# A change to a kernel

A Trainium2 kernel in raw Bass. Each change is traced through the code before it is run; then its result is given, and at the end why.

## The inputs

From the reference program:

~~~python
kernel_name = 'mk_cond_seq_d1_seqx_r2_4bd396'
~~~

The reference program's inputs, by name, type and shape:

~~~text
x: float32 [8, 1024, 512]
cond_1024: float32 [8, 512]
L0_cond_Wqkv: float32 [512, 1536]
L0_cond_Wproj: float32 [512, 512]
L0_cond_bproj: float32 [512]
L0_cond_W1: float32 [512, 2048]
L0_cond_b1: float32 [2048]
L0_cond_W2: float32 [2048, 512]
L0_cond_b2: float32 [512]
L0_cond_g1: float32 [512]
L0_cond_be1: float32 [512]
L0_cond_g2: float32 [512]
L0_cond_be2: float32 [512]
L0_cond_Wada: float32 [512, 3072]
L0_cond_bada: float32 [3072]
~~~

## The kernel

This version passes the check below. Parts that the changes do not touch are left out, as marked.

~~~python
from contextlib import ExitStack
import concourse.bass as bass
from concourse import mybir
ALU = mybir.AluOpType
ACT = mybir.ActivationFunctionType
AX_X = mybir.AxisListType.X
F32 = mybir.dt.float32
F32R = mybir.dt.float32r
BF16 = mybir.dt.bfloat16
P = 128
EPS = 1e-5
MASKED = -1e30
# ... lines 13 to 16 left out
NCH = 20
SLOTS = NCH // 2
BODY_STEPS = 2 * NCH
BODY_SLOTS = 2 * SLOTS
ERING = 8
SRING = 2
XB = 512
NXR = XB // P
AHEAD = 3
A_TURNS = 4
A_NQK, A_NV = 8, 4
A_ITEMS = A_NQK + A_NV
A_MM = 12
A_SHARES = ((6, 0, 6), (2, 8, 2), (6, 0, 6), (1, 5, 1, 5), (2, 8, 2), (5, 1, 5, 1)) * 2
A_STORE_LAG = 2
LATE_END, HIGH_LATE, LOW_LATE, STORE_LATE = 5, 2, 3, 4
Q, K = 0, 1
HIGH = (1, 0)
LOW = (0, 1)
QK_RING = 4
# ... lines 37 to 57 left out
INVERT_AT, INVERT_FIRST_AT = {5: (0,), 7: (1,), 14: (2,), 15: (3,)}, {6: (0,), 7: (1,), 14: (2,), 15: (3,)}
PROJECT_AT = (4, 5)
RESIDUAL_AT = (5, 6)
STATS_AT, RSTD_AT, NORM_AT, TURN2_AT, MODULATE2_AT, REST_AT = 7, 8, 9, {9: (0,), 10: (1,), 11: (2,), 12: (3,)}, 12, 15
ROWS_HI_AT, ROWS_LO_AT = 13, 14
TURN2_SECOND_AT, SOONER = {9: (0, 1), 10: (2,), 11: (3,)}, 1
FINISH_AT = OUT_LAG - 1
FIRST_LOAD_AT, FIRST_GATES_AT, FIRST_RELOAD_AT = 12, 20, 30
FIRST_PROJECT_AT, FIRST_RSTD_AT, FIRST_MODULATE_AT = (25, 26), 28, 37
FIRST_HIDDEN = 2
LAST_OUT = ((13, 0), (14, 0), (13, 1), (15, 0), (14, 1), (15, 1))
W2_SHIFT, W2_EARLY, W2_EARLY_AT = 4, 2, 36
PIECE_BODY = 13
PIECE_AT = {7: 0, 15: 1, 23: 2, 31: 3}
PIECE_LOW_LAG = 2
SMALL = sum(-(-n // 8) * 8 for n in (128, 64, 64, 32, 24, 8, 4, 4, 32, 64, 32, 128))
def score_chunks():
    out = []
    for quarter in reversed(range(4)):
        for kt in range(2 * quarter + 2):
            q0 = max(QUART * quarter, P * kt)
            out.append((quarter, kt, q0, QUART * (quarter + 1) - q0))
    return out
MAXES = (
    (((4, 0, 0, 512),), None),
    (((5, 0, 0, 512),), None),
    (((6, 0, 0, 512),), None),
    (((0, 0, 0, 128), (2, 0, 0, 384)), slice(0, 4, 3)),
    (((1, 0, 0, 256), (5, 1, 512, 256)), slice(1, 4, 2)),
    (((7, 1, 512, 512),), slice(3, 4)),
    (((3, 0, 0, 512),), slice(3, 4)),
    (((4, 1, 512, 128), (6, 1, 512, 384)), slice(0, 4, 3)),
    (((7, 0, 0, 512),), None),
)
NMX = len(MAXES)
MASKED_PIECES = [n for n, (_, diag) in enumerate(MAXES) if diag is not None]
def placed(chunks):
    return [(*chunk, sum(c[3] for c in chunks[:n])) for n, chunk in enumerate(chunks)]
CHUNKS = score_chunks()
# ... lines 97 to 103 stand in the diff
    groups = SUM_GROUPS[with_a]
    n = next(n for n, g in enumerate(groups) if i in g)
    last = groups[n - SRING][-1]
    return (h * len(groups) + n) % SRING, groups[n], last if n >= SRING else last - SLOTS
SUMS_END = {with_a: [g[-1] for g in groups] for with_a, groups in SUM_GROUPS.items()}
assert all({groups[-2][-1], groups[-1][-1]} <= set(DIAG_SLOTS) and groups[-1] == (9,) for groups in SUM_GROUPS.values())
LAST_SLOT = {CHUNKS[2 * i][0]: i for i in DIAG_SLOTS}
assert len(CHUNKS) == NCH and SLOTS % SRING == 0
assert sorted((qt, part) for chunks, _ in MAXES for qt, part, _, _ in chunks) == \
    [(qt, part) for qt in range(8) for part in range(1 + qt // 4)]
def item_at(s):
    for n, shares in enumerate(A_SHARES):
        if s < len(shares):
            return n, sum(shares[:s]), sum(shares[:s + 1])
        s -= len(shares)
    return None
def item_ended(s):
    at = item_at(s) if s >= 0 else None
    return at[0] if at and at[2] == A_MM and at[1] < A_MM else None
def mod_place(n, half):
    return (32 * (2 * n + half), 0, 0) if n < 2 else (32 * (n - 2), 1, 256 * half)
def wait(eng, sem, value):
    if isinstance(value, int) and value <= 0:
        return
    eng.wait_ge(sem, value)
def build(nc, x, cond, Wqkv, Wproj, bproj, W1, b1, W2, b2, g1, be1, g2, be2, Wada, bada, out):
    B, T, D = x.shape
    H, HD = 16, 32
    F = W1.shape[1]
    KT = D // P
    FT = F // P
    ROWS = B * T
    QK3 = 3 * D
    SCALE = float(HD) ** -0.5
    IPB = H // GH
    NIT = B * IPB
# ... lines 140 to 152 left out
    with ExitStack() as keep:
        sems = {}
        def sem(name):
            if name not in sems:
                sems[name] = keep.enter_context(nc.semaphore(name))
            return sems[name]
        def sb(stack, name, shape, dt=F32):
            return stack.enter_context(nc.sbuf_tensor(name, shape, dt))
        def sb_full_low(stack, name, shape):
            with nc.sbuf_tensor(name + "_full", shape, F32) as full:
                pass
            return full, sb(stack, name + "_l", shape, F32R)
# ... lines 165 to 177 left out
        qk_hl = sb(att, "qk_hl", [P, QK_RING, 2, XB])
        vout = sb(att, "vout", [P, V_RING, D])
        with nc.sbuf_tensor("wada", [P, 6, KT, D], F32) as wada:
# ... lines 181 to 253 left out
        qk_stored = [sem(f"qk_stored{s}") for s in range(QK_RING)]
        v_stored = [sem(f"v_stored{s}") for s in range(V_RING)]
        o_stored = [sem(f"o_stored{s}") for s in range(2)]
        A_NLO = A_NQK
# ... lines 258 to 267 left out
        def mod_turned(n, k):
            at = mod_place(n, k // 2)[0]
            return psS[:, at // 32, k * B:(k + 1) * B]
# ... lines 271 to 278 left out
        def normalised(ia):
            return xn_first if isinstance(ia, int) and ia <= AHEAD else xin[:]
        def modulated(ia, k):
            return normalised(ia).rearrange("p r (k c) -> p k r c", k=KT)[:, k]
        def ended(u, s, with_a, after_a):
            if s >= 0:
                return (u + AHEAD, item_ended(s)) if with_a and item_ended(s) is not None else None
            return (u - 1 + AHEAD, item_ended(s + BODY_STEPS)) if after_a and item_ended(s + BODY_STEPS) is not None \
                else None
        def formed(u, s, lag, late, with_a, after_a):
            if (s - late) % NCH == LATE_END:
                return ended(u, s - late, with_a, after_a)
            return ended(u, s - lag, with_a, after_a) if (s - lag) % NCH != LATE_END else None
        def item_bank(n, alone):
            return n % 2 if alone and n <= TURN_AFTER_ALONE[0] else 1
        def turn_bank(ia, k, alone):
            return 1 if not alone else 0 if ia > 0 else k % 2
        def key_cols(kt, par):
            c = P * kt + (T if kt < 2 and par else 0)
            return slice(c, c + P)
        block = keep.enter_context(nc.Block())
        @block.sync
        def _(sp):
            sp.dma_start(csb[:], cond).then_inc(sem("cond_loaded"), 16)
            for n in range(2):
                sp.dma_start(wada[:, n], wa_v[:, :, n * D:(n + 1) * D]).then_inc(sem(f"wada_loaded{n}"), 16)
            def load_x(ia, r):
                if r == 0:
                    if isinstance(ia, int) and ia <= AHEAD + 1:
                        wait(sp, sem("xn_ready"), ia)
                    else:
                        sp.wait_ge(sem("xm_lo"), ia * KT)
                    past(sp, "sp")
                sp.dma_start(xin[:, r], x_rows[bass.ds(ia * XB + r * P, P)]).then_inc(sem(f"x_loaded{r}"), 16)
            for r in range(NXR):
                load_x(0, r)
            for c in range(3):
                sp.dma_start(wqkv[:, :, c * D:(c + 1) * D], wq_v[:, :, c * D:(c + 1) * D])\
                  .then_inc(sem(f"wqkv_loaded{c}"), 16)
            for r in range(NXR):
                load_x(1, r)
            for n in range(2, 6):
                sp.dma_start(wada[:, n], wa_v[:, :, n * D:(n + 1) * D]).then_inc(sem(f"wada_loaded{n}"), 16)
            def store_gates():
                for n in (2, 5):
                    at, part, _ = mod_place(n, 0)
                    sp.wait_ge(sem("mod_ready"), n + 3)
# ... lines 326 to 332 stand in the diff
            def o_store(u, it, n):
                i = u * 2 + it
                b, hg = i // IPB, i % IPB
                sp.wait_ge(sem("o_copied"), i * 4 + n + 1)
                past(sp, "sp")
                cols = bass.ds(b * T + QUART * (3 - n), QUART)
                sp.dma_start(o_dram[bass.ds(hg * P, P), cols], o_sb[:, n % 2, 0:QUART]).then_inc(o_stored[n % 2], 16)
                sp.dma_start(s_dram[bass.ds(hg * GH, GH), cols], o_sb[0:P:HD, n % 2, QUART:2 * QUART])\
                  .then_inc(o_stored[n % 2], 16)
            def load_rows(u, ahead, p, kind, tile, cols, done):
                b, hg = group(u, ahead)
                src = qk_dram[kind, hg].rearrange("(j c) s r -> j c s r", j=GH) if isinstance(u, int) else \
                    qk_dram[kind, bass.ds(hg, 1)].rearrange("a (j c) s r -> (a j) c s r", j=GH)
                src = src[:, :, :, bass.ds(b * T + QUART * p, QUART)]
                sp.dma_start(tile[0:2 * HD, :, cols].bitcast(F32), src.rearrange("j c s r -> (c s) j r"))\
                  .then_inc(done[p], 16)
                sp.dma_start(tile[2 * HD:3 * HD, :, cols].bitcast(F32),
                             src[:, :, HIGH[kind]].rearrange("j c r -> c j r")).then_inc(done[p], 16)
            def load_k(u, ahead, p):
                wait(sp, sem("scores_ready"),
                     u * (2 * BODY_STEPS) + (ahead - 1) * (2 * NCH) + (4 * (LAST_SLOT[p] + 1) if p else 0))
                past(sp, "sp")
                c = QUART * p if p or ahead % 2 == 0 else T
                load_rows(u, ahead, p, K, kst, slice(c, c + QUART), k_loaded)
            def load_q(u, ahead, p):
                wait(sp, sem("scores_ready"), u * (2 * BODY_STEPS) + (ahead - 1) * (2 * NCH) + 4 * (LAST_SLOT[p] + 1))
                past(sp, "sp")
                c = QUART * (p % 2)
                load_rows(u, ahead, p, Q, qst[:, p // 2], slice(c, c + QUART), q_loaded)
            def load_max(u, ahead):
                b, hg = group(u, ahead)
                if isinstance(u, int) and u == 0 and ahead < 2:
                    own = {2 * hg + kind: 2 + 1 for kind in (Q, K)}
                else:
                    own = dict.fromkeys(range(QK_RING), (b + 1) * (2 * A_NQK // QK_RING))
                for s, stores in own.items():
# ... lines 369 to 372 left out
                for tile, kind in ((kmx, K), (qmx, Q)):
                    src = qk_dram[kind, hg, :, HIGH[kind]] if isinstance(u, int) else \
                        qk_dram[kind, bass.ds(hg, 1), :, HIGH[kind]].rearrange("a p r -> (a p) r")
                    sp.dma_start(tile[:, ahead % 2, :].bitcast(F32), src[:, bass.ds(b * T, T)])\
                      .then_inc(max_loaded[ahead % 2], 16)
            def load_v(u, ahead):
# ... lines 379 to 382 left out
                wait(sp, sem("pv_done"), u * BODY_SLOTS + (ahead - 1) * SLOTS)
# ... lines 384 to 386 left out
            for n in range(A_NQK):
# ... lines 388 to 393 left out
            for n in range(A_NQK):
# ... lines 395 to 411 left out
            for n in range(2, A_NQK):
# ... lines 413 to 422 left out
            def load_gate(dst, m, u, done):
                b = u // IPB
                src = mod_dram[m, b] if isinstance(u, int) else \
# ... lines 426 to 435 left out
            def load_gate2(u, par):
                wait(sp, sem("y_added"), 2 * (u - 1) if not isinstance(u, int) or u > 0 else 0)
# ... lines 438 to 454 left out
            def load_first_gates():
                for n in range(QK_RING):
                    sp.wait_ge(qk_stored[n], NXB * A_NQK // QK_RING * 16)
# ... lines 458 to 464 left out
            def load_piece(u, q):
                n = (u - PIECE_BODY) * 4 + q
                sp.wait_ge(sem("a_formed"), NXB * A_ITEMS)
                if isinstance(u, int) and u == NU - 1:
# ... lines 469 to 474 left out
            def body(u, with_a, with_ln, after_a, pieces):
                last = isinstance(u, int) and u == NU - 1
                for s in range(BODY_STEPS):
# ... lines 478 to 492 left out
                    if r in O_STORE_AT:
                        back, n = O_STORE_AT[r]
                        if not (isinstance(u, int) and u == 0 and h < back):
                            o_store(u, h - back, n)
                    item = formed(u, s, A_STORE_LAG, STORE_LATE, with_a, after_a)
                    if item and item[1] < A_NQK:
                        a_store(*item)
# ... lines 500 to 519 left out
            sp.wait_ge(sem("pv_done"), NIT * SLOTS)
# ... lines 521 to 544 left out
        def _(pe):
# ... lines 546 to 551 left out
            def modulation(first, end):
# ... lines 553 to 556 left out
                for k in range(KT):
                    for n, half in jobs:
                        at, part, c = mod_place(n, half or 0)
                        cols = slice(0, D) if half is None else slice(256 * half, 256 * (half + 1))
                        w = cols.stop - cols.start
                        mm = pe.matmul(psT[at:at + B, part, c:c + w], sT[:, k, :], wada[:, n, k, cols],
                                       start=(k == 0), stop=(k == KT - 1), skip_group_check=True)
                mm.then_inc(sem("mod_formed"), 1)
            def mod_turn(shift, scale, ready):
                pe.wait_ge(sem("mod_ready"), ready)
                for n in (shift, scale):
                    for k in range(KT):
                        at, part, first = mod_place(n, k // 2)
                        mm = pe.transpose(mod_turned(n, k), mod[at:at + B, part, first + k % 2 * P:first + (k % 2 + 1) * P],
                                          ident[at:at + B, at:at + B])
# ... lines 572 to 574 left out
            def a_turn(ia, k, alone):
# ... lines 576 to 578 left out
                if not alone:
                    pe.wait_ge(sem("a_copied"), (ia - 1) * A_ITEMS + TURN_AFTER[k])
                elif ia > 0 and k == 0:
                    pe.wait_ge(sem("a_copied"), (ia - 1) * A_ITEMS + TURN_AFTER_ALONE[0])
# ... lines 583 to 589 left out
            def a_item(ia, n, first, end, alone, turns):
                bank = item_bank(n, alone)
                if first == 0:
# ... lines 593 to 596 left out
                    elif alone and n == 1:
                        pe.wait_ge(sem("a_copied"), ia * A_ITEMS)
                    elif alone and n <= TURN_AFTER_ALONE[0]:
                        pe.wait_ge(sem("a_copied"), ia * A_ITEMS + n - 1)
                    elif turns and n in TURN_AFTER:
                        pe.wait_ge(sem("a_modulated"), (ia + 1) * A_TURNS + TURN_AFTER.index(n) + 1)
                    else:
                        pe.wait_ge(sem("a_copied"), ia * A_ITEMS + n)
                for q in range(first, end):
# ... lines 606 to 609 left out
                    if n < A_NQK:
# ... lines 611 to 613 left out
                    else:
                        m = n - A_NQK
                        a, w = ((xm_h, wqkv_h), (xm_h, wqkv_l), (xm_l, wqkv_h))[q % 3]
                        mm = pe.matmul(psA[:, bank, :], a[:, k, m * P:(m + 1) * P], w[:, k, 2 * D:3 * D], **ends)
                    if n == A_ITEMS - 1 and q % 3 == 2 and k < KT - 1:
# ... lines 619 to 621 left out
            def max_item(u, ahead, n, masks):
# ... lines 623 to 634 left out
                if masks and diag is not None:
                    for h in range(GH):
                        at = psS[:, h].rearrange("p (j c) -> p j c", c=P)[:, diag]
                        mm = pe.matmul(at, ident_b[:], mask_b[:].to_broadcast([P, len(chunks) if diag.step else 1, P]),
# ... lines 639 to 661 left out
            def added_sums(u, t, with_a):
                h, i = divmod(t, SLOTS)
                place, slots, _ = sum_place(h, i, with_a)
                pe.wait_ge(sem("added"), (u * 2 + h) * SLOTS + i + 1)
# ... lines 666 to 671 left out
            def values(u, t):
                if t < 0:
                    u, t = u - 1, t + BODY_SLOTS
                h, i = divmod(t, SLOTS)
# ... lines 676 to 694 left out
            def diagonal_sums(u, t):
# ... lines 696 to 698 left out
                h, i = divmod(t, SLOTS)
                it = u * 2 + h
                if i in DIAG_SLOTS:
# ... lines 702 to 707 left out
                    pe.wait_ge(sem("added"), it * SLOTS + i + 1)
# ... lines 709 to 715 left out
            def project(u, par, r):
                if isinstance(u, int) and u == 0 and r == 0:
# ... lines 718 to 720 left out
                wait(pe, sem("gated"), NR * (u - 1) + r + 1 if not isinstance(u, int) or u > 0 else 0)
# ... lines 722 to 728 left out
            def body(u, with_a, with_ln):
                last = isinstance(u, int) and u == NU - 1
                for s in range(BODY_STEPS):
# ... lines 732 to 737 left out
                    sums = slot and s // 2 >= 2 and (s // 2 - 2) % SLOTS in [i for i in SUMS_END[with_a] if i not in DIAG_SLOTS]
# ... lines 739 to 747 left out
                    at = item_at(s) if with_a else None
                    late = s % 2 == 1 and at is not None and at[1] == 0
                    if at and not late:
                        a_item(u + AHEAD, *at, False, with_ln)
# ... lines 752 to 765 left out
                    if late:
                        a_item(u + AHEAD, *at, False, with_ln)
# ... lines 768 to 771 left out
            for ia in range(AHEAD):
                for n in range(A_ITEMS):
                    if ia == 0 and n < 2:
                        pe.wait_ge(sem("wqkv_lo"), n + 1)
                    if ia == 0 and n == A_NQK:
# ... lines 777 to 800 left out
            def hidden(u, par, m):
                if m == 0:
                    pe.wait_ge(sem("rows_lo"), u + 1)
                if isinstance(u, int) and u == 0 and m == 0:
                    pe.wait_ge(sem("exp_done"), NU * BODY_STEPS * 2)
                if isinstance(u, int) and u == 0 and m == 2:
# ... lines 807 to 815 left out
            def mlp_rows(u, m, r):
                if m == 0:
                    wait(pe, sem("gated2"), 2 * u - 1 + r if not isinstance(u, int) or u > 0 else 0)
# ... lines 819 to 823 left out
            def mlp_out(u, m):
                if isinstance(u, int) and u == 0 and m % 2 == 0:
# ... lines 826 to 830 left out
            def rows(u, par, prepare):
                for m in range(FT):
                    if not (isinstance(u, int) and u == 0 and m < FIRST_HIDDEN):
# ... lines 834 to 839 left out
                    elif not (isinstance(u, int) and u == 0):
# ... lines 841 to 852 left out
            for m, r in LAST_OUT:
                pe.wait_ge(sem("h_lo"), (NA - 1) * FT + m + 1)
                mm = mlp_rows(NA - 1, m, r)
                if m == FT - 1:
                    mm.then_inc(sem("last_done"), 1)
        @block.scalar
        def _(act):
            def load_bada(n, half):
                at, part, c = mod_place(n, half or 0)
                cols = slice(n * D, (n + 1) * D) if half is None else slice(n * D + 256 * half, n * D + 256 * (half + 1))
                act.dma_start(bada_sb[at:at + B, part, c:c + cols.stop - cols.start], bada[cols].partition_broadcast(B))\
                   .then_inc(sem(f"bada_loaded{part}"), 16)
            for n in range(2):
                for half in range(2):
                    load_bada(n, half)
            for n, v in enumerate((g1, be1, g2, be2)):
                act.dma_start(gb[:, n], v).then_inc(sem("small_loaded"), 16)
            act.wait_ge(sem("cond_turned"), 1)
            act.activation(silu[:, 0], psA[:, 0, 0:KT * B], ACT.Exp, scale=-1.0).then_inc(sem("cond_exp"), 1)
            act.dma_start(b1c[:], b1).then_inc(sem("small_loaded"), 16)
            for n in range(2, 6):
                load_bada(n, None)
            def a_modulate(ia, k, alone):
                b = ia // 2
                act.wait_ge(sem("a_turned"), ia * A_TURNS + k + 1)
                ca, cb = (coef[:, w, b, k:k + 1] if isinstance(ia, int) else
                          coef[:, w, bass.ds(b, 1), k] for w in (0, 1))
                act.activation(modulated(ia, k), psA[:, turn_bank(ia, k, alone), :].rearrange("p (r c) -> p r c", c=P),
                               ACT.Identity, scale=ca, bias=cb).then_inc(sem("a_modulated"), 1)
            def a_copy(ia, n, alone):
                if n < A_NQK:
                    wait(act, qk_stored[n % QK_RING], (ia * (A_NQK // QK_RING) + n // QK_RING) * 16)
                    dst, src = qk_hl[:, n % QK_RING, LOW[n % 2]], psA[:, item_bank(n, alone), :]
                else:
                    m = n - A_NQK
                    wait(act, v_stored[m % V_RING], (ia * (A_NV // V_RING) + m // V_RING) * 16)
# ... lines 889 to 894 stand in the diff
                if s % 2 == 0:
                    wait(act, sem("pv_done"), u * BODY_SLOTS + s // 2 - 2)
                    wait(act, sem("added"), u * BODY_SLOTS + s // 2 - 3)
                for hp in range(2):
                    act.wait_ge(sem("scores_ready"), (u * BODY_STEPS + s) * 2 + hp + 1)
                    act.activation(e[:, s % ERING, 2 * hp:2 * hp + 2, 0:w], score_bank(s, hp, with_a)[:, :, 0:w],
                                   ACT.Exp, scale=SCALE).then_inc(sem("exp_done"), 1)
            def o_copy(u, it, n):
                i = u * 2 + it
                wait(act, o_stored[n % 2], i * 64 + n // 2 * 32)
                act.wait_ge(sem("pv_done"), i * SLOTS + LAST_SLOT[3 - n] + 1)
                act.activation(o_sb[:, n % 2, :], psO, ACT.Copy).then_inc(sem("o_copied"), 1)
            def piece_high(u, q):
                n = (u - PIECE_BODY) * 4 + q
                act.wait_ge(sem(f"w1p_loaded{q}"), (u - PIECE_BODY + 1) * 16)
                act.activation(wa_h[:, bass.ds(n, 1)], wa[:, bass.ds(n, 1)], ACT.Copy)\
                   .then_inc(sem("w1p_hi"), 1)
            def v_store(ia, n):
                m = n - A_NQK
                act.wait_ge(sem("a_copied"), ia * A_ITEMS + n + 1)
                past(act, "act")
                act.dma_start(v_dram[bass.ds(ia * XB + m * P, P)], vout[:, m]).then_inc(v_stored[m], 16)
            def place_max(u, ahead, half):
                wait(act, sem("scores_ready"),
                     u * (2 * BODY_STEPS) + (ahead - 1) * (2 * NCH) + 4 * (LAST_SLOT[2 * half] + 1))
                act.wait_ge(sem("m_turned"), u * 2 + ahead + 1)
                past(act, "act")
                act.dma_start(qst[96:97, half].rearrange("a j q -> a (j q)").bitcast(F32),
                              m_row[16 * half:16 * half + 16, :].bitcast(F32)).then_inc(m_loaded[half], 16)
            def modulate2(u, par):
                b = u // IPB
                act.wait_ge(sem("turned2"), 4 * u + 4)
                for k in range(KT):
                    ca, cb = (coef[:, w, b, k:k + 1] if isinstance(u, int) else
                              coef[:, w, bass.ds(b, 1), k] for w in (2, 3))
                    a = act.activation(a_full[par][:, k, :], a_full[par][:, k, :], ACT.Identity, scale=ca, bias=cb)
                a.then_inc(sem("y2_done"), 1)
            def w2_high(n):
                if n == 0:
                    act.wait_ge(sem("pv_done"), NIT * SLOTS - 2)
                    act.wait_ge(sem("added"), NIT * SLOTS - 2)
                if n == W2_EARLY:
                    act.wait_ge(sem("added"), NIT * SLOTS)
                act.wait_ge(sem(f"w2_loaded{n}"), 16)
                act.activation(w2_piece(w2_h, n), w2_piece(w2_full, n), ACT.Copy).then_inc(sem("w2_hi"), 1)
            def body(u, with_a, with_ln, after_a, pieces):
                last = isinstance(u, int) and u == NU - 1
                for s in range(BODY_STEPS):
                    h, r = divmod(s, NCH)
                    if r in O_COPY_AT:
                        back, n = O_COPY_AT[r]
                        if not (isinstance(u, int) and u == 0 and h < back):
                            o_copy(u, h - back, n)
                    exps(u, s, with_a)
# ... lines 949 to 954 stand in the diff
                        a_copy(u + AHEAD, item_ended(s), False)
                    if with_ln and s in TURN_AT:
                        a_modulate(u + AHEAD + 1, TURN_AT.index(s), False)
                    if s in PIECE_AT and PIECE_AT[s] < pieces:
                        piece_high(u, PIECE_AT[s])
                    if last and s == FIRST_MODULATE_AT:
                        act.wait_ge(sem("small_loaded"), 5 * 16)
                        modulate2(0, 0)
            def wqkv_high(c):
# ... lines 964 to 973 stand in the diff
                a_modulate(0, k, True)
            for c in (1, 2):
                wqkv_high(c)
            for ia in range(AHEAD):
# ... lines 978 to 984 stand in the diff
                        a_modulate(ia + 1, TURN_AFTER_ALONE.index(n), True)
                    if (ia, n) == PLACE_ALONE_AT:
                        place_max(0, 0, 1)
                v_store(ia, A_ITEMS - 1)
            act.wait_ge(sem("masks_ready"), 1)
            act.activation(mask_b[:], mask_q[:, 0], ACT.Copy).then_inc(sem("products_ready"), 1)
            act.wait_ge(sem("ident_ready"), 1)
            act.activation(ident_b[:], ident[:], ACT.Copy).then_inc(sem("products_ready"), 1)
            body(0, True, True, False, 0)
            for u in range(1, NU - AHEAD - 1):
                body(u, True, True, True, 0)
            body(NU - AHEAD - 1, True, False, True, 0)
            body(NU - AHEAD, False, False, True, 4)
            body(NU - 2, False, False, False, 4)
            body(NU - 1, False, False, False, 2)
            o_copy(NU - 1, 1, 2)
            act.preload_act_table(ACT.Gelu)
            w2_high(0)
            o_copy(NU - 1, 1, 3)
            def gelu(u, m):
                wait(act, sem("mlp_done"), u * FT + m - 3)
                act.wait_ge(sem("hidden_ready"), u * FT + m + 1)
                act.activation(h_full[:, m % 4, :], psH[:, m % 4, 0:RA], ACT.Gelu, bias=b1c[:, m:m + 1])\
                   .then_inc(sem("gelu_done"), 1)
            def rows(u, par, prepare):
                for m in range(FT):
                    if isinstance(u, int) and u == 0 and m % 2 == 1 and m + 1 < FT:
                        w2_high((m + 1) // 2)
                    gelu(u, m)
                    if prepare and m == MODULATE2_AT - (SOONER if isinstance(u, int) and u == 0 else 0):
                        modulate2(u + 1, 1 - par)
            for par in range(2):
                rows(par, par, True)
            with act.Fori(1, NA // 2 - 1) as uu:
                for par in range(2):
# ... lines 1020 to 1023 left out
        def _(dve):
# ... lines 1025 to 1032 left out
            def wqkv_low(c):
                dve.wait_ge(sem("wqkv_hi"), c + 1)
                cols = slice(c * D, (c + 1) * D)
                dve.tensor_tensor(wqkv_l[:, :, cols], wqkv[:, :, cols], wqkv_h[:, :, cols].bitcast(F32),
                                  ALU.subtract).then_inc(sem("wqkv_lo"), 1)
            def modulation(part, w):
                dve.wait_ge(sem(f"bada_loaded{part}"), 4 * 16)
                dve.wait_ge(sem("mod_formed"), part + 1)
                for at in range(0, P, 32):
                    dve.tensor_tensor(mod[at:at + B, part, 0:w], psT[at:at + B, part, 0:w], bada_sb[at:at + B, part, 0:w],
# ... lines 1043 to 1052 left out
                       .then_inc(sem("coef_ready"), 1)
            def ln_stats(ia, r):
                dve.wait_ge(sem(f"x_loaded{r}"), 16 * (ia + 1))
                dve.bn_stats(stats[:, r], xin[:, r]).then_inc(sem("ln_stats"), 1)
            def ln_aggregate(ia):
                for r in range(NXR):
                    dve.wait_ge(sem("ln_stats"), ia * NXR + r + 1)
                    past(dve, "dve")
                    dve.bn_aggr(aggr[:, r], stats[:, r]).then_inc(sem("ln_aggr"), 1)
                dve.wait_ge(sem("ln_aggr"), ia * NXR + NXR)
                dve.tensor_scalar_add(veps[:], aggr[:, :, 1], EPS).then_inc(sem("ln_veps"), 1)
            def normalise(ia, r):
                dve.wait_ge(sem("ln_rstd"), ia + 1)
                if isinstance(ia, int) and 0 < ia <= AHEAD:
                    dve.wait_ge(sem("xm_lo"), ia * KT)
                a = dve.tensor_scalar(normalised(ia)[:, r], xin[:, r], aggr[:, r, 0:1], rstd[:, r:r + 1],
                                      ALU.subtract, ALU.mult)
                if r == NXR - 1:
                    a.then_inc(sem("xn_ready"), 1)
            def layer_norm(ia):
                for r in range(NXR):
                    ln_stats(ia, r)
                ln_aggregate(ia)
                if ia == 0:
                    modulation(0, 256)
                for r in range(NXR):
                    normalise(ia, r)
            def a_split(ia, k):
                dve.wait_ge(sem("a_modulated"), ia * A_TURNS + k + 1)
                if not (isinstance(ia, int) and ia == 0):
                    past(dve, "dve")
                    if k < KT - 1:
                        dve.wait_ge(sem("xm_freed"), (ia - 1) * (KT - 1) + k + 1)
                    else:
                        dve.wait_ge(sem("a_formed"), ia * A_ITEMS)
                high, low = (t[:, k].rearrange("p (r c) -> p r c", c=P) for t in (xm_h, xm_l))
# ... lines 1089 to 1100 stand in the diff
                if n == 0:
                    wait(dve, sem("max_joined"), i)
                dve.wait_ge(sem("max_formed"), i * NMX + n + 1)
                if masks and diag is not None:
                    at = psS[:].rearrange("p h (j c) -> p h j c", c=P)[:, :, diag]
                    dve.tensor_tensor(at, at, mask_q[:].to_broadcast([P, GH, len(chunks), P]), ALU.add)\
                       .then_inc(sem("max_masked"), 1)
                    dve.wait_ge(sem("max_masked"), i * len(MASKED_PIECES) + MASKED_PIECES.index(n) + 1)
                for qt, part, _, w, col in placed(chunks):
                    reduce = dve.tensor_reduce(mx[:, part, :, qt], psS[:, :, col:col + w], AX_X, ALU.max)
                reduce.then_inc(sem("max_reduced"), 1)
            def max_join(u, ahead):
                i = u * 2 + ahead
                dve.wait_ge(sem("max_reduced"), i * NMX + NMX)
                first, second = (mx[:, part].rearrange("p h (s t) -> p s h t", s=2) for part in range(2))
                dve.tensor_tensor(mxc[:], first, second, ALU.max).then_inc(sem("max_joined"), 1)
            def max_row(u, ahead):
                i = u * 2 + ahead
                for s in range(2):
                    wait(dve, m_loaded[s], i * 16)
                dve.wait_ge(sem("max_turned"), i + 1)
                dve.tensor_copy(m_row[:], psS[0:GH * KTN, 0, 0:P]).then_inc(sem("m_turned"), 1)
            def body(u, with_a, with_ln, after_a):
                last = isinstance(u, int) and u == NU - 1
                for s in range(BODY_STEPS):
                    h, r = divmod(s, NCH)
                    if r == JOIN_AT and not (last and h == 1):
                        max_join(u, h + 1)
                    if r == MAX_TURN_AT and not (last and h == 1):
                        max_row(u, h + 1)
                    if with_a and s == SPLIT_LAST_AT and not (isinstance(u, int) and u == 0):
                        a_split(u + AHEAD, KT - 1)
                    if with_ln and s in SPLIT_AT:
                        a_split(u + AHEAD + 1, SPLIT_AT[s])
                    if r in MAX_AT:
# ... lines 1136 to 1144 stand in the diff
                        ln_aggregate(u + AHEAD + 1)
                    if with_ln and s in LN_NORM_AT:
                        normalise(u + AHEAD + 1, LN_NORM_AT.index(s))
            layer_norm(0)
            dve.wait_ge(sem("small_loaded"), 5 * 16)
            coefficients(0, 0, 1)
            wqkv_low(0)
            for k in range(KT):
                a_split(0, k)
            wqkv_low(1)
            dve.wait_ge(sem("mx_set"), 1)
            dve.wait_ge(sem("masks_ready"), 1)
            for ia in range(AHEAD):
                for n in range(A_ITEMS):
                    if (ia, n) in MAX_ALONE_AT:
                        max_item(0, *MAX_ALONE_AT[ia, n], True)
                    if (ia, n) == TURN_ALONE_AT:
                        max_join(0, 0)
                        max_row(0, 0)
                    if n == 3 and ia < AHEAD - 1:
                        layer_norm(ia + 1)
                    if (ia, n) == (0, MOD_FORM_AT + 1):
                        modulation(1, D)
                    if (ia, n) == (1, 0):
                        coefficients(1, 3, 4)
                    if (ia, n) == (AHEAD - 1, 2):
                        for r in range(NXR):
                            ln_stats(AHEAD, r)
                        ln_aggregate(AHEAD)
                    if (ia, n) == (AHEAD - 1, 4):
                        for r in range(NXR):
                            normalise(AHEAD, r)
                    if n == A_ITEMS - 1:
                        for k in range(KT - 1):
                            a_split(ia + 1, k)
                a_split(ia + 1, KT - 1)
# ... lines 1181 to 1190 left out
            def attended(u, par):
                dve.wait_ge(sem("sums_inverted"), KT * (u + 1))
                wait(dve, sem("hidden_ready"), (u - 1) * FT if not isinstance(u, int) or u > 1 else 0)
                dve.tensor_tensor(a_full[par][:], oin[:, 0], oin[:, 1], ALU.mult)\
                   .then_inc(sem("att_ready"), 1)
            def attended_split(u, par):
# ... lines 1197 to 1199 left out
                dve.tensor_tensor(a_l[par][:], a_full[par][:], a_h[par][:].bitcast(F32), ALU.subtract)\
# ... lines 1201 to 1208 left out
            def residual(u, par, r):
# ... lines 1210 to 1213 left out
                if r == 0:
                    dve.wait_ge(sem("xc_based"), u + 1)
                    wait(dve, sem(f"out_stored{par}"), (u // 2) * 16 if isinstance(u, int) else u * 8 - 8 * par)
# ... lines 1217 to 1228 left out
            def norm(u, par):
                dve.wait_ge(sem("ln2_rstd"), u + 1)
                for r in range(NR):
                    a = dve.tensor_scalar(xc[:, r], x1[par][:, r], aggr2[:, r, 0:1], rstd2[:, r:r + 1],
                                          ALU.subtract, ALU.mult)
# ... lines 1234 to 1251 left out
            def rows_low(u, par):
                dve.wait_ge(sem("rows_hi"), u + 1)
                dve.tensor_tensor(a_l[par][:], a_full[par][:], a_h[par][:].bitcast(F32), ALU.subtract)\
# ... lines 1255 to 1276 left out
            def prepare_step(u, par, m):
                second = isinstance(u, int) and u == 1
# ... lines 1279 to 1301 left out
            def rows(u, par, prepare, inverts):
                for m in range(FT):
                    hidden_high(u, m)
                    if m == FINISH_AT and not (isinstance(u, int) and u == 0):
                        finish(u - 1, 1 - par)
                    if isinstance(u, int) and u == 0 and m == 0:
# ... lines 1308 to 1311 left out
                    at = INVERT_FIRST_AT if isinstance(u, int) and u == 0 else INVERT_AT
                    for k in at.get(m, ()) if inverts else ():
# ... lines 1314 to 1330 left out
        def _(pool):
# ... lines 1332 to 1344 left out
            def low(dst, full, high):
                return pool.tensor_tensor(dst, full, high.bitcast(F32), ALU.subtract)
# ... lines 1347 to 1349 left out
            def a_low(ia, n):
                if n < A_NQK:
                    pool.wait_ge(sem("qk_hi"), ia * A_NQK + n + 1)
                    at = qk_hl[:, n % QK_RING, LOW[n % 2]]
                    pool.tensor_tensor(at.bitcast(F32R), at, qk_hl[:, n % QK_RING, HIGH[n % 2]],
                                       ALU.subtract).then_inc(sem("a_lo_done"), 1)
            def mask(u, s):
                if s % NCH in DIAG:
                    pool.wait_ge(sem("exp_done"), (u * BODY_STEPS + s) * 2 + 2)
                    past(pool, "pool")
                    at = e[:, s % ERING, :, 0:P]
                    pool.affine_select(out=at, in_=at, compare_op=ALU.is_ge, fill=0.0, base=0,
                                       pattern=[[0, GH], [1, P]], channel_multiplier=-1).then_inc(sem("masked"), 1)
            def half_add(u, t, with_a):
                h, i = divmod(t, SLOTS)
# ... lines 1365 to 1371 left out
                    pool.tensor_tensor(es[:, place], es[:, place], e[:, 2 * t % ERING], ALU.add)\
                        .then_inc(sem("half_added"), 1)
            def add(u, t, with_a):
                h, i = divmod(t, SLOTS)
                place, slots, last = sum_place(h, i, with_a)
                first, second, to = e[:, 2 * t % ERING], e[:, (2 * t + 1) % ERING], es[:, place]
                if i in DIAG_SLOTS:
                    pool.wait_ge(sem("masked"), (u * 2 + h) * len(DIAG) + 2 * DIAG_SLOTS.index(i) + 2)
                    first, second, to = first[:, :, P:QUART], second[:, :, 0:P], to[:, :, 0:P]
                else:
                    pool.wait_ge(sem("exp_done"), (u * BODY_STEPS + 2 * t + 2) * 2)
                if i != slots[0]:
                    pool.wait_ge(sem("half_added"), (u * 2 + h) * HALF_ADDS + HALF_ADDED.index(i) + 1)
                    if i in DIAG_SLOTS:
                        to = es[:, place, :, P:QUART]
                    pool.tensor_tensor(to, to, second, ALU.add).then_inc(sem("added"), 1)
                    return
                if last % SLOTS in DIAG_SLOTS:
                    wait(pool, sem("pv_done"), u * BODY_SLOTS + h * SLOTS + last + 1)
                else:
                    wait(pool, sem("summed"), (u * 2 + h) * len(OTHER_SLOTS) + OTHER_SLOTS.index(last) + 1)
                past(pool, "pool")
                pool.tensor_tensor(to, first, second, ALU.add).then_inc(sem("added"), 1)
            def piece_low(u, q, part):
                n = (u - PIECE_BODY) * 4 + q
                cols = slice(part * 512, (part + 1) * 512)
                pool.wait_ge(sem("w1p_hi"), n + 1)
                low(wa_l[:, bass.ds(n, 1), cols], wa[:, bass.ds(n, 1), cols], wa_h[:, bass.ds(n, 1), cols])\
                    .then_inc(sem("w1p_lo"), 1)
            def rstd_2(u):
                pool.wait_ge(sem("ln2_veps"), u + 1)
                pool.tensor_tensor(rstd2[:], veps2[:], power[:, 0:NR], ALU.pow).then_inc(sem("ln2_rstd"), 1)
            def body(u, with_a, with_ln, after_a, pieces):
                for s in range(BODY_STEPS):
                    mask(u, s)
                    if s % 2 == 0:
# ... lines 1408 to 1416 stand in the diff
                        rstd_2(0)
                    for part in range(2):
                        q = PIECE_AT.get(s - PIECE_LOW_LAG - 2 * part)
                        if q is not None and q < pieces:
                            piece_low(u, q, part)
            a_rstd(0)
            pool.wait_ge(sem("wqkv_hi"), 3)
            for k in range(KT):
                low(wqkv_l[:, k, 2 * D:3 * D], wqkv[:, k, 2 * D:3 * D], wqkv_h[:, k, 2 * D:3 * D])\
                    .then_inc(sem("wqkv_lo_pool"), 1)
            for ia in range(AHEAD):
                for n in range(A_ITEMS):
                    if n == 3:
                        a_rstd(ia + 1)
                    a_low(ia, n)
            pool.wait_ge(sem("xm_lo"), (AHEAD + 1) * KT)
            past(pool, "pool")
            body(0, True, True, False, 0)
            with pool.Fori(1, NU - AHEAD - 1) as u:
                body(u, True, True, True, 0)
            body(NU - AHEAD - 1, True, False, True, 0)
            body(NU - AHEAD, False, False, True, 4)
            body(NU - 2, False, False, False, 4)
            body(NU - 1, False, False, False, 2)
            def w2_low(n):
                pool.wait_ge(sem("w2_hi"), n + 1)
                low(w2_piece(w2_l, n), w2_piece(w2_full, n), w2_piece(w2_h, n)).then_inc(sem("w2_lo"), 1)
            def hidden_low(u, m):
                pool.wait_ge(sem("h_hi"), u * FT + m + 1)
                low(h_l[:, m % 4, :], h_full[:, m % 4, :], h_h[:, m % 4, :]).then_inc(sem("h_lo"), 1)
            def rows(u, prepare):
                for m in range(FT):
                    hidden_low(u, m)
                    if isinstance(u, int) and u == 0 and m % 2 == 1 and m + 1 < FT:
                        w2_low((m + 1) // 2)
# ... lines 1452 to 1483 left out
~~~

## The check

Each version is built for the chip and then run in the instruction-level simulator with its race detector on. The run must end, and the outputs must be finite and agree with the reference within bounds. A version can fail by a data race, a semaphore race, a deadlock, NaN or inf, wrong values, a read of memory that it has not written, or a refusal by the build. The simulator fills memory that was never written with NaN and refuses most reads of bytes that still belong to an earlier tile.

## Change 1, to the kernel above

~~~diff
--- before.py
+++ after.py
@@ -97,7 +97,7 @@
 DIAG = [c for c, (_, kt, q0, _) in enumerate(CHUNKS) if q0 == P * kt]
 DIAG_SLOTS = [i for i in range(SLOTS) if 2 * i in DIAG]
 OTHER_SLOTS = [i for i in range(SLOTS) if i not in DIAG_SLOTS]
-SUM_GROUPS = {True: [(0, 1, 2), (3,), (4, 5)] + [(i,) for i in range(6, SLOTS)], False: [(i,) for i in range(SLOTS)]}
+SUM_GROUPS = {True: [(0, 1, 2, 3), (4, 5, 6), (7, 8), (9,)], False: [(i,) for i in range(SLOTS)]}
 HALF_ADDED = [i for g in SUM_GROUPS[True] for i in g[1:]]
 HALF_ADDS = len(HALF_ADDED)
 def sum_place(h, i, with_a):
@@ -326,7 +326,10 @@
                     past(sp, "sp")
                     sp.dma_start(mod_dram[n], mod[at:at + B, part]).then_inc(sem("mod_stored"), 16)
             def a_store(ia, n):
-                sp.wait_ge(sem("a_lo_done"), ia * A_NLO + n + 1)
+                if isinstance(ia, int) and ia < AHEAD:
+                    sp.wait_ge(sem("a_lo_done"), ia * A_NLO + n + 1)
+                else:
+                    sp.wait_ge(sem("a_lo_body"), (ia - AHEAD) * A_NLO + n + 1)
                 past(sp, "sp")
                 sp.dma_start(qk_dram[n % 2, n // 2, :, :, bass.ds(ia * XB, XB)],
                              qk_hl[:, n % QK_RING]).then_inc(qk_stored[n % QK_RING], 16)
@@ -889,6 +892,10 @@
                     dst, src = vout[:, m % V_RING], psA[:, item_bank(n, alone), :]
                 act.wait_ge(sem("a_formed"), ia * A_ITEMS + n + 1)
                 act.activation(dst, src, ACT.Copy).then_inc(sem("a_copied"), 1)
+            def a_high(ia, n):
+                act.wait_ge(sem("a_copied"), ia * A_ITEMS + n + 1)
+                act.activation(qk_hl[:, n % QK_RING, HIGH[n % 2]].bitcast(F32R), qk_hl[:, n % QK_RING, LOW[n % 2]],
+                               ACT.Copy).then_inc(sem("qk_hi"), 1)
             def exps(u, s, with_a):
                 c = s % NCH
                 w = CHUNKS[c][3]
@@ -949,6 +956,9 @@
                     item = ended(u, s - 1, with_a, after_a)
                     if item and item[1] >= A_NQK:
                         v_store(*item)
+                    item = formed(u, s, 1, HIGH_LATE, with_a, after_a)
+                    if item and item[1] < A_NQK:
+                        a_high(*item)
                     if r in PLACE_AT and not (last and h + PLACE_AT[r][0] == 2):
                         place_max(u, h + PLACE_AT[r][0], PLACE_AT[r][1])
                     if with_a and item_ended(s) is not None:
@@ -964,10 +974,6 @@
                 act.wait_ge(sem(f"wqkv_loaded{c}"), 16)
                 cols = slice(c * D, (c + 1) * D)
                 act.activation(wqkv_h[:, :, cols], wqkv[:, :, cols], ACT.Copy).then_inc(sem("wqkv_hi"), 1)
-            def a_high_alone(ia, n):
-                act.wait_ge(sem("a_copied"), ia * A_ITEMS + n + 1)
-                act.activation(qk_hl[:, n % QK_RING, HIGH[n % 2]].bitcast(F32R), qk_hl[:, n % QK_RING, LOW[n % 2]],
-                               ACT.Copy).then_inc(sem("qk_hi"), 1)
             wqkv_high(0)
             act.wait_ge(sem("coef_ready"), KT)
             for k in range(A_TURNS):
@@ -978,7 +984,7 @@
                 for n in range(A_ITEMS):
                     a_copy(ia, n, True)
                     if n < A_NQK:
-                        a_high_alone(ia, n)
+                        a_high(ia, n)
                     if n > A_NQK:
                         v_store(ia, n - 1)
                     if n in TURN_AFTER_ALONE:
@@ -1089,12 +1095,12 @@
                 dve.tensor_copy(high, modulated(ia, k)).then_inc(sem("xm_hi"), 1)
                 dve.wait_ge(sem("xm_hi"), ia * KT + k + 1)
                 dve.tensor_tensor(low, modulated(ia, k), high.bitcast(F32), ALU.subtract).then_inc(sem("xm_lo"), 1)
-            def a_high(ia, n):
+            def a_low(ia, n):
                 if n < A_NQK:
-                    dve.wait_ge(sem("a_copied"), ia * A_ITEMS + n + 1)
-                    full = qk_hl[:, n % QK_RING, LOW[n % 2]]
-                    dve.tensor_tensor(qk_hl[:, n % QK_RING, HIGH[n % 2]].bitcast(F32R), full, full, ALU.max)\
-                       .then_inc(sem("qk_hi"), 1)
+                    dve.wait_ge(sem("qk_hi"), ia * A_NQK + n + 1)
+                    at = qk_hl[:, n % QK_RING, LOW[n % 2]]
+                    dve.tensor_tensor(at.bitcast(F32R), at, qk_hl[:, n % QK_RING, HIGH[n % 2]],
+                                      ALU.subtract).then_inc(sem("a_lo_body"), 1)
             def max_item(u, ahead, n, masks):
                 i = u * 2 + ahead
                 chunks, diag = MAXES[n]
@@ -1136,9 +1142,9 @@
                         d, n = MAX_AT[r]
                         if not (last and h + d >= 2):
                             max_item(u, h + d, n, with_a)
-                    item = formed(u, s, 1, HIGH_LATE, with_a, after_a)
+                    item = formed(u, s, 1, LOW_LATE, with_a, after_a)
                     if item:
-                        a_high(*item)
+                        a_low(*item)
                     if with_ln and s in LN_STATS_AT:
                         ln_stats(u + AHEAD + 1, LN_STATS_AT.index(s))
                     if with_ln and s == LN_AGGR_AT:
@@ -1408,9 +1414,6 @@
                         half_add(u, s // 2, with_a)
                     else:
                         add(u, s // 2, with_a)
-                    item = formed(u, s, 1, LOW_LATE, with_a, after_a)
-                    if item:
-                        a_low(*item)
                     if with_ln and s == LN_AGGR_AT:
                         a_rstd(u + AHEAD + 1)
                     if isinstance(u, int) and u == NU - 1 and s == FIRST_RSTD_AT:
~~~

### Trace

1. Hunks in order.
- `SUM_GROUPS[True]` becomes `[(0, 1, 2, 3), (4, 5, 6), (7, 8), (9,)]`. This touches the `es` places, `half_added`, `added`, `summed`, `pv_done`, and through `SUMS_END` the PE sums.
- SP `a_store` waits on `a_lo_done` for `ia < AHEAD` and on the new `a_lo_body` afterwards.
- ACT gains `a_high`, which writes the HIGH half of `qk_hl` and increments `qk_hi`.
- The ACT body calls `a_high` with lag 1 and `HIGH_LATE`.
- `a_high_alone` is removed, and the prologue calls `a_high`.
- DVE `a_high` becomes `a_low`, which waits on `qk_hi`, writes LOW and increments `a_lo_body`.
- The DVE body calls `a_low` with `LOW_LATE`.
- The Pool body loses its `a_low` call.

2. Chunks and asserts. `score_chunks` gives quarter 3 chunks 0-7, quarter 2 chunks 8-13, quarter 1 chunks 14-17 and quarter 0 chunks 18-19. Then `DIAG` = 6, 7, 12, 13, 16, 17, 18, 19, `DIAG_SLOTS` = 3, 6, 8, 9 and `OTHER_SLOTS` = 0, 1, 2, 4, 5, 7. Each new group is exactly the slots of one quarter. The assert needs `groups[-2][-1]` = 8 and `groups[-1][-1]` = 9 in `DIAG_SLOTS`, and `groups[-1] == (9,)`. All of that holds.

3. Places in `es`. With four groups, `(h * 4 + n) % 2` gives 0, 1, 0, 1 for both halves. The group starts reuse these slots: n=0 waits on slot 8-10 = -2, n=1 on -1, n=2 on slot 3, n=3 on slot 6. Does the place agree across bodies? The preceding body ends with slot 8 at place 0 and slot 9 at place 1, with 4 groups as with 10. The first False body therefore finds `last` -2 and -1 on the right places.

4. Pool `add` for grouped diagonal slots. Slot 3 is now `i != slots[0]`. It waits for `masked` and `half_added`, then runs `to = es[:, place, :, P:QUART]` with `second[:, :, 0:P]`. Chunk 7 covers queries 896 to 1023, the upper 128 columns of the quarter, so the columns fit. `HALF_ADDED` is 1, 2, 3, 5, 6, 8 and `HALF_ADDS` is 6; slot 3 in half h waits for `(u*2+h)*6 + 3`, the third half-add of that half. No earlier group had a diagonal slot after its first, so this branch becomes live only now, and it is already written for that case. The head of `half_add`, with its wait for the mask, is left out.

5. Pool blocking. Slot 7 starts at Pool step 15 and waits for `pv_done` of slot 3 (base + 4). The `sums` test on PE has a lag of two slots for the non-diagonal group ends; if the diagonal slots lag about as much, slot 3 is near PE step 10. Slot 9 at step 19 waits for slot 6, near step 16. Slot 0 at step 1 waits for slot 8 of the previous half, near step 0 of this half.
ACT at step s needs `added` only up to `s // 2 - 3`, so at step 20 it needs 7 (slots 0 to 6). Those adds precede the Pool wait of step 19. No cycle appears.

6. The e ring: is it released too early? Chunk s overwrites s-8, which is in slot `s // 2 - 4`. `added >= s // 2 - 3` covers that slot, half-add included, because the add of a slot comes after its half-add and waits for it. The `pv_done` threshold is one slot stronger.

7. PE sums. In with_a bodies, `SUMS_END[True]` is 3, 6, 8, 9, all diagonal, so the non-diagonal list is empty and `sums` is never true. The sums must all come from `diagonal_sums`, whose matmuls are left out. The `summed` count rests on it.
In False bodies Pool waits for `(u*2+h)*6 + OTHER_SLOTS.index(last) + 1`, which assumes six counts per half from the earlier bodies. In with_a bodies Pool never waits on `summed`, since all `last` values are diagonal. Where `summed` is incremented is left out. If only `added_sums` increments it, the first False body would hang; the printed lines do not decide this. The visible grouped-diagonal branch in `add` shows the summing code written with such groups in view.

8. ACT `a_high` steps. Items end at steps 2, 5, 8, 12, 15, 19, 22, 25 for n = 0 to 7. `formed` with lag 1 and late 2 runs high at 3, 7, 9, 13, 16, 20, 23, 27. Each comes after the ACT copy at its end step, and the wait `a_copied >= ia*12+n+1` names exactly that copy. The V items are filtered by `item[1] < A_NQK`. The operands are those of the prologue's copy: F32 SBUF in, F32R SBUF out. On one engine the program order also keeps the slot safe: `a_copy` waited on `qk_stored` of the ring slot before writing, and the store covers both halves.

9. DVE `a_low` steps: 3, 8, 9, 13, 16, 20, 23, 28. It waits for `qk_hi >= ia*8+n+1`. ACT alone now increments `qk_hi`, 24 times in the prologue and then from ia=3 on in item order, so the counts line up with no second incrementer. The subtract reads LOW and HIGH after the ACT write and read have completed. Output F32R from F32 inputs is the form that `a_split` already uses on this engine. Both inputs start at the same partition, so the quadrant hang that the Trainium skill describes for the Vector engine does not arise.

10. Stores. SP stores with lag 2, late 4: steps 4, 9, 10, 14, and so on. For u=0, ia=3 takes the else branch and waits `a_lo_body >= n+1`; DVE gives these in order 0 to 7. In the loop, ia = u+3 gives `u*8+n+1`. In the prologue `ia < AHEAD` stays on Pool's `a_lo_done`, which reaches 24. Separate semaphores keep two engines from filling one count. Visible waits on `a_lo_done` exist only in `a_store`.

11. Removed Pool block: its wait on `qk_hi` and its write of LOW move to DVE whole. Does another visible Pool step rely on that wait? The masks, adds, `a_rstd` and pieces use `exp_done`, `masked`, `pv_done` and their own semaphores. The body of `past` is left out.

12. Deadlock through the new DVE wait. DVE at step 3 waits on ACT step 3, after `exps(3)`. ACT there waits on scores, which PE forms; the DVE `max_item` of the same step comes before `a_low`, so PE gets its reductions first. ACT's `a_copy` of item 4 at step 15 waits for the store of item 0, whose low half is at DVE step 3. Item 5 at step 19 waits for item 1, low at step 8. Both lie well behind.

13. Weighing. The high/low move closes at every printed line: `qk_hi` from one engine, `a_lo_body` from one engine, ring reuse through `qk_stored`. The riskiest new access is PE's read of `es` for groups that end on a diagonal slot, together with the `summed` count in the later bodies. The closest printed closing lines are `wait(pool, sem("pv_done"), u * BODY_SLOTS + h * SLOTS + last + 1)` and the `i in DIAG_SLOTS` branch of `add`, which treat such groups properly. The forecast is that the version passes; the residual risk is a hang on `summed` or wrong sums in the hidden PE lines.

Verdict before the run: it passes the check (chance of passing: 77 in 100).

### Result

The version passed the check. It also gave the right result on a Trainium2 chip.

## Why change 1 passed

A near version failed with a semaphore race:

~~~text
SemaphoreRace: DVE (I-23607) increments semaphore 140:a_lo_done from 24 to 25 and is not ordered after SP (I-203)'s wait for it >= 22, which can be met by Pool (I-25158) (incremented it to 22) and also by this update: on hardware the wait may pass after either.
~~~

From that version to this one:

~~~diff
--- before.py
+++ after.py
@@ -327,5 +327,8 @@
                     sp.dma_start(mod_dram[n], mod[at:at + B, part]).then_inc(sem("mod_stored"), 16)
             def a_store(ia, n):
-                sp.wait_ge(sem("a_lo_done"), ia * A_NLO + n + 1)
+                if isinstance(ia, int) and ia < AHEAD:
+                    sp.wait_ge(sem("a_lo_done"), ia * A_NLO + n + 1)
+                else:
+                    sp.wait_ge(sem("a_lo_body"), (ia - AHEAD) * A_NLO + n + 1)
                 past(sp, "sp")
                 sp.dma_start(qk_dram[n % 2, n // 2, :, :, bass.ds(ia * XB, XB)],
@@ -1098,5 +1101,5 @@
                     at = qk_hl[:, n % QK_RING, LOW[n % 2]]
                     dve.tensor_tensor(at.bitcast(F32R), at, qk_hl[:, n % QK_RING, HIGH[n % 2]],
-                                      ALU.subtract).then_inc(sem("a_lo_done"), 1)
+                                      ALU.subtract).then_inc(sem("a_lo_body"), 1)
             def max_item(u, ahead, n, masks):
                 i = u * 2 + ahead
~~~

The change could most easily have broken at the low halves: the prologue's are still formed on Pool (`a_low` there increments `a_lo_done`, 3 × 8 = 24 counts), while the body's move to DVE.

The near version let both engines increment `a_lo_done`. Its message names SP's wait for `>= 22`, which is `a_store(2, 5)`: 2·8 + 5 + 1. Pool supplies 22, but DVE's first body increment, 24 to 25, is ordered neither after that wait nor after Pool's increment to 22. The printed lines show why the ordering stops there. DVE's item (3, 0) needs `qk_hi`, and ACT's copy for it waits `qk_stored[0]` for (3·2 + 0)·16 = 96. That covers the stores of ring slot 0 through (2, 4), whose wait was 21. Nothing in that chain covers (2, 5). A DVE count could therefore stand in for Pool's 22nd, and SP could store an item whose low half is not formed.

This version separates the counts: DVE does `.then_inc(sem("a_lo_body"), 1)`, and SP waits `(ia - AHEAD) * A_NLO + n + 1` once `ia` reaches `AHEAD`. Each semaphore has one incrementing engine, in item order. The deciding rule comes from the message: a wait must not be open to an increment from another engine that is ordered neither after the wait nor after the increments the wait counts. In the kernel before the change, Pool alone incremented `a_lo_done`.

The trace in hindsight. The forecast was right. Step 10 decided it: "Separate semaphores keep two engines from filling one count" is what the near version lacked, although step 13 ranked the `es` sums as the riskier place. Steps 5 and 7 rest on unprinted PE lines (the lag of the diagonal slots, `diagonal_sums`, where `summed` is incremented), step 4 on the unprinted head of `half_add`, step 11 on the unprinted `past` and `a_rstd`. The pass settles for the simulator the doubt over `summed` and the grouped diagonal sums: no hang and no wrong value there. The separate chip run also gave the right result.

To carry over. When part of a job moves to another engine and the rest stays, check every semaphore both now increment: an earlier wait can be met by the new engine's first increment if that is ordered neither after the wait nor after the increments the wait counts, so give the moved part its own semaphore and rebase its count.
